# A change to a kernel

A Trainium2 kernel in Tile for eight cores. Each change is traced through the code before it is run; then its result is given, and at the end why.

## The reference

~~~python
import numpy as np
import jax
import jax.numpy as jnp
def _softmax(x, axis=-1):
    return jax.nn.softmax(x, axis=axis)
def _gelu(x):
    return jax.nn.gelu(x, approximate=True)
def _silu(x):
    return jax.nn.silu(x)
def _sigmoid(x):
    return jax.nn.sigmoid(x)
def _layernorm(x, axis=-1, eps=1e-5):
    m = jnp.mean(x, axis=axis, keepdims=True)
    v = jnp.var(x, axis=axis, keepdims=True)
    return (x - m) / jnp.sqrt(v + eps)
def _scatter_add(tgt, idx, src, axis=0):
    return tgt.at[idx].add(src)
def _segment_sum(src, seg, n):
    return jax.ops.segment_sum(src, seg, n)
kernel_name = 'mk_adj_preln_d1_adj_512_981dc4'
def setup_float32(seed: int = 0):
    np.random.seed(seed)
    _w = jnp.asarray
    def _rec_inputs():
        import jax
        import jax.numpy as jnp
        _gk = jax.random.key(0)
        x = 7.22e-05 + 1 * jax.random.normal(jax.random.fold_in(_gk, 1), (16, 1024, 512), jnp.float32)
        _a = jax.random.bernoulli(jax.random.fold_in(_gk, 2), 0.00390625, (16, 1024, 1024))
        _a = jnp.logical_or(_a, jnp.swapaxes(_a, -1, -2))
        _a = jnp.logical_or(_a, jnp.eye(1024, dtype=bool))
        _af = _a.astype(jnp.float32)
        _af = _af * jax.random.uniform(jax.random.fold_in(_gk, 3), (16, 1024, 1024), jnp.float32, 0.05, 1)
        adj = _af
        return x, adj
    x, adj = _rec_inputs()
    def _L0_gnn_setup():
        import jax, jax.numpy as jnp
        import numpy as np
        B, N, D = (8, 2048, 512)
        key = jax.random.key(0)
        ks = jax.random.split(key, 8)
        scale = 0.5 / np.sqrt(D)
        x = jax.random.normal(ks[0], (B, N, D), dtype=jnp.float32)
        adj = jax.random.uniform(ks[1], (B, N, N), dtype=jnp.float32)
        Wq_w = jax.random.normal(ks[2], (D, D), dtype=jnp.float32) * scale
        Wk_w = jax.random.normal(ks[3], (D, D), dtype=jnp.float32) * scale
        Wv_w = jax.random.normal(ks[4], (D, D), dtype=jnp.float32) * scale
        Wq_b = jnp.zeros((D,), dtype=jnp.float32)
        Wk_b = jnp.zeros((D,), dtype=jnp.float32)
        Wv_b = jnp.zeros((D,), dtype=jnp.float32)
        return {'x': x, 'adj': adj, 'Wq_w': Wq_w, 'Wq_b': Wq_b, 'Wk_w': Wk_w, 'Wk_b': Wk_b, 'Wv_w': Wv_w, 'Wv_b': Wv_b}
    _L0_gnn_all = _L0_gnn_setup()
    _L0_gnn_in = {k: v for k, v in _L0_gnn_all.items() if k in ('Wq_w', 'Wq_b', 'Wk_w', 'Wk_b', 'Wv_w', 'Wv_b', )}
    del _L0_gnn_all
    return {
        "x": x,
        "adj": adj,
        "L0_gnn_Wq_w": _L0_gnn_in["Wq_w"],
        "L0_gnn_Wq_b": _L0_gnn_in["Wq_b"],
        "L0_gnn_Wk_w": _L0_gnn_in["Wk_w"],
        "L0_gnn_Wk_b": _L0_gnn_in["Wk_b"],
        "L0_gnn_Wv_w": _L0_gnn_in["Wv_w"],
        "L0_gnn_Wv_b": _L0_gnn_in["Wv_b"],
    }
def reference_float32(x, adj, L0_gnn_Wq_w, L0_gnn_Wq_b, L0_gnn_Wk_w, L0_gnn_Wk_b, L0_gnn_Wv_w, L0_gnn_Wv_b):
    import jax
    import jax.numpy as jnp
    def _L0_gnn_ref(x, adj, Wq_w, Wq_b, Wk_w, Wk_b, Wv_w, Wv_b):
        import jax, jax.numpy as jnp
        import numpy as np
        B, N, D = (8, 2048, 512)
        query = jnp.einsum('bnd,od->bno', x, Wq_w) + Wq_b
        keyt = jnp.einsum('bnd,od->bno', x, Wk_w) + Wk_b
        value = jnp.einsum('bnd,od->bno', x, Wv_w) + Wv_b
        weight = jnp.einsum('bqd,bkd->bqk', query, keyt)
        weight = adj * jnp.exp(weight)
        weight = weight / jnp.sum(weight, axis=2, keepdims=True)
        return jnp.einsum('bqk,bkd->bqd', weight, value)
    h = jnp.maximum(_layernorm(x, axis=-1), 0.0)
    x = x + _L0_gnn_ref(h, adj, L0_gnn_Wq_w, L0_gnn_Wq_b, L0_gnn_Wk_w, L0_gnn_Wk_b, L0_gnn_Wv_w, L0_gnn_Wv_b)
    return x
_drawn_inputs = setup_float32
def setup_float32(seed=0):
    import zlib
    import numpy as np
    out = dict(_drawn_inputs(seed))
    spreads = {'L0_gnn_Wq_b': (0.0, 0.1), 'L0_gnn_Wk_b': (0.0, 0.1), 'L0_gnn_Wv_b': (0.0, 0.1)}
    factors = {}
    for name, (base, spread) in spreads.items():
        noise = np.random.default_rng([zlib.crc32(name.encode()), seed]).standard_normal(out[name].shape)
        drawn = base * np.exp(spread * noise) if base else spread * noise
        out[name] = jnp.asarray(drawn.astype(out[name].dtype))
    for name, factor in factors.items():
        out[name] = (out[name] * factor).astype(out[name].dtype)
    return out
def setup_inputs():
    return {k: jnp.asarray(v).astype(jnp.bfloat16) for k, v in setup_float32(0).items()}
def reference(**inputs):
    out = reference_float32(**{k: v.astype(jnp.float32) for k, v in inputs.items()})
    return jax.tree.map(lambda v: v.astype(jnp.bfloat16), out)
~~~

## The kernel

This version passes the check below.

~~~python
from concourse import mybir, bass
from concourse.libnrt import ArmIdentity
from concourse.kernels.custom_comms.operand import get_peer_info
from concourse.masks import make_identity
BF = mybir.dt.bfloat16
F32 = mybir.dt.float32
ALU = mybir.AluOpType
AF = mybir.ActivationFunctionType
ET = mybir.EngineType
N, D, EPS = 1024, 512, 1e-5
P = "L0_gnn_"
ALL = [list(range(8))]
def input_shard_spec():
    s = ("core_a", "core_b", "hbm")
    return {"x": (s, None, None), "adj": (s, None, None)}
def kernel(tc, ins, outs):
    nc = tc.nc
    x, adj, out = ins["x"], ins["adj"], outs[0]
    ov = out.rearrange("(r b) (t p) d -> r b t p d", r=8, p=128)
    pa = {}
    for k in range(128):
        a = ArmIdentity(k, n=128)
        pa[a.logical] = a.pa
    with (
        tc.tile_pool(name="const", bufs=1) as const,
        tc.tile_pool(name="recvp", bufs=1) as recvp,
        tc.tile_pool(name="work", bufs=2) as work,
        tc.tile_pool(name="small", bufs=4) as small,
        tc.tile_pool(name="psmm", bufs=4, space=bass.MemoryType.PSUM) as psmm,
        tc.tile_pool(name="psu", bufs=2, space=bass.MemoryType.PSUM) as psu,
        tc.tile_pool(name="psr", bufs=2, space=bass.MemoryType.PSUM) as psr,
    ):
        hrT = const.tile([128, 4, 4, 2, 4, 32], BF, name="hrT")
        warm = hrT[:].rearrange("p e c u a s -> p (e c u a s)")[:, 0:512]
        nc.vector.memset(warm, 0.0)
        ident = const.tile([128, 128], BF, name="ident")
        make_identity(nc, ident[:])
        ones = const.tile([128, 1], BF, name="ones")
        nc.vector.memset(ones[:], 1.0)
        epst = const.tile([128, 1], F32, name="epst")
        nc.vector.memset(epst[:], EPS)
        mhalf = const.tile([128, 8], F32, name="mhalf")
        nc.vector.memset(mhalf[:], -0.5)
        wq = const.tile([128, 4, D], BF, name="wq")
        wk = const.tile([128, 4, D], BF, name="wk")
        wv = const.tile([128, 4, D], BF, name="wv")
        bq = const.tile([128, 4], BF, name="bq")
        bv = const.tile([128, D], BF, name="bv")
        x0p = [const.tile([128, 2, D], BF, name=f"x0p{g}") for g in range(4)]
        x1 = const.tile([128, 8, D], BF, name="x1")
        a4 = [[const.tile([128, 16, 256], BF, name=f"a4_{b}_{h}") for h in range(2)] for b in range(2)]
        recv = [recvp.tile([128, 7, D], BF, name=f"recv{k}") for k in range(8)]
        PAIRS = ((0, 1), (2, 3), (4, 5), (6, 7))
        def xt(b, t):
            if b == 1:
                return x1[:, t, :]
            g = next(g for g in range(4) if t in PAIRS[g])
            return x0p[g][:, PAIRS[g].index(t), :]
        xv = x.rearrange("b (t p) d -> b p t d", p=128)
        def load_x0(g):
            t = PAIRS[g][0]
            nc.sync.dma_start(x0p[g][:], xv[0, :, t:t + 2, :])
        def load_a(b, h):
            for q in range(4):
                src = adj[b, h * 512:(h + 1) * 512, q * 256:(q + 1) * 256].rearrange("(p r) c -> r p c", r=32)
                nc.sync.dma_start(a4[b][h][q * 32:(q + 1) * 32], src)
        wqv = ins[P + "Wq_w"].rearrange("(c p) d -> p c d", p=128)
        wkv = ins[P + "Wk_w"].rearrange("(c p) d -> p c d", p=128)
        wvv = ins[P + "Wv_w"].rearrange("(c p) d -> p c d", p=128)
        load_x0(0)
        for c in range(4):
            if c == 1:
                load_x0(1)
            nc.sync.dma_start(wq[:, c, :], wqv[:, c, :])
            nc.sync.dma_start(wk[:, c, :], wkv[:, c, :])
        nc.sync.dma_start(bq[:], ins[P + "Wq_b"].rearrange("(c p) -> p c", p=128))
        load_x0(2)
        load_x0(3)
        nc.sync.dma_start(wv[:], wvv)
        load_a(0, 0)
        nc.sync.dma_start(bv[:], ins[P + "Wv_b"][None, :].to_broadcast([128, D]))
        nc.sync.dma_start(x1[:], xv[1])
        load_a(0, 1)
        load_a(1, 0)
        load_a(1, 1)
        m = const.tile([128, 4, D], BF, name="m")
        wvt = const.tile([128, 4, D], BF, name="wvt")
        cb = const.tile([128, 4], F32, name="cb")
        mv0 = [const.tile([128, 2, 2], F32, name=f"mv0_{g}") for g in range(4)]
        rs0 = [const.tile([128, 2], F32, name=f"rs0_{g}") for g in range(4)]
        mv1 = const.tile([128, 8, 2], F32, name="mv1")
        rs1 = const.tile([128, 8], F32, name="rs1")
        nb1 = const.tile([128, 8], F32, name="nb1")
        hT = [const.tile([128, 4, N], BF, name=f"hT{b}") for b in range(2)]
        bgd = []
        def fill(n):
            for _ in range(n):
                if bgd:
                    bgd.pop(0)()
        def dummies(n):
            ps = psu.tile([128, 512], F32, name="u")
            for _ in range(n):
                nc.tensor.matmul(ps[:], warm[:, 0:128], warm, start=True, stop=True)
        def bn0(st, g, k):
            nc.vector.bn_stats(st[:, k, :], x0p[g][:, k, :])
        def agg0(st, g):
            for k in range(2):
                nc.vector.bn_aggr(mv0[g][:, k, :], st[:, k, :])
        def sqrt0(g):
            nc.scalar.activation(rs0[g][:], mv0[g][:, :, 1], AF.Sqrt, bias=epst[:])
        def stats0(g):
            st = small.tile([128, 2, 6], F32, name="st")
            for k in range(2):
                bn0(st, g, k)
            agg0(st, g)
            sqrt0(g)
        def norm0(g):
            nc.vector.reciprocal(rs0[g][:], rs0[g][:])
            res = []
            for k in range(2):
                hn = small.tile([128, D], BF, name="hn")
                nc.vector.tensor_scalar(hn[:], x0p[g][:, k, :], mv0[g][:, k, 0:1], rs0[g][:, k:k + 1], ALU.subtract, ALU.mult)
                res.append(hn)
            return res
        def transpose_h(T, hn, dve=False):
            hv = hT[0][:].rearrange("p c (t q s) -> p c t q s", t=8, q=4)
            ps = psu.tile([128, 4, 128], BF, name="u")
            for c in range(4):
                nc.tensor.transpose(ps[:, c, :], hn[:, c * 128:(c + 1) * 128], ident[:])
            t0 = (T % 2) * 4
            dst = hv[:, :, t0:t0 + 4, T // 2, :]
            src = ps[:].rearrange("p c (t s) -> p c t s", t=4)
            if dve:
                nc.vector.tensor_scalar(dst, src, 0.0, None, ALU.max)
            else:
                nc.scalar.activation(dst, src, AF.Relu)
        def make_m(pss, ocs):
            for oc in ocs:
                for dc in range(4):
                    nc.tensor.matmul(pss[dc][:], wq[:, oc, dc * 128:(dc + 1) * 128], wk[:, oc, :], start=oc == 0, stop=oc == 3)
        def make_cb():
            ps = psr.tile([128, 4], F32, name="rsum")
            for ec in range(4):
                for oc in range(4):
                    nc.tensor.matmul(ps[:, ec:ec + 1], wk[:, oc, ec * 128:(ec + 1) * 128], bq[:, oc:oc + 1], start=oc == 0, stop=oc == 3)
            nc.scalar.copy(cb[:], ps[:])
        def make_wvt(oc):
            ps = psmm.tile([128, 4, 128], BF, name="mm")
            for dc in range(4):
                nc.tensor.transpose(ps[:, dc, :], wv[:, oc, dc * 128:(dc + 1) * 128], ident[:])
            nc.scalar.copy(wvt[:, :, oc * 128:(oc + 1) * 128], ps[:])
        def make_g(b, gT, ib, nf=0, ecs=((0,), (1,), (2,), (3,)), mid=None):
            hv = hT[b][:].rearrange("p c (t q s) -> p c q t s", t=8, q=4)
            for grp in ecs:
                pss = {}
                for ec in grp:
                    ps = psmm.tile([128, 512], F32, name="mm")
                    pss[ec] = ps
                for dc in range(4):
                    for ec in grp:
                        nc.tensor.matmul(pss[ec][:], m[:, dc, ec * 128:(ec + 1) * 128], hv[:, dc, ib * 2:ib * 2 + 2],
                                         start=dc == 0, stop=dc == 3)
                if mid:
                    mid()
                for ec in grp:
                    nc.scalar.activation(gT[:, ec, ib * 512:(ib + 1) * 512], pss[ec][:], AF.Identity, bias=cb[:, ec:ec + 1])
                    fill(nf)
        def make_v(b, v, ts, nf=0):
            for t in ts:
                ps = psmm.tile([128, D], F32, name="mm")
                for dc in range(4):
                    nc.tensor.matmul(ps[:], hT[b][:, dc, t * 128:(t + 1) * 128], wvt[:, dc, :], start=dc == 0, stop=dc == 3)
                nc.scalar.copy(v[:, t, :], ps[:])
                fill(nf)
        def transpose_a(b, q):
            at = work.tile([128, 8, 256], BF, name="at", bufs=3)
            def one(t):
                src = a4[b][q // 2][:, (q % 2) * 8:(q % 2) * 8 + 8, t * 32:(t + 2) * 32].rearrange("p a (t s) -> p t a s", t=2)
                nc.vector.transpose(at[:, t:t + 2, :].rearrange("p t (a r) -> p t a r", r=32), src)
            for t in range(0, 8, 2):
                bgd.append(lambda t=t: one(t))
            return at
        def scores(b, gT, at, i0, n, nf=1, defer=False):
            w = work.tile([128, 8, n], BF, name="w", bufs=3)
            k = 512 // n
            o = i0 % 256
            for t0 in range(0, 8, k):
                ps = psmm.tile([128, k, n], F32, name="mm")
                for t in range(k):
                    for dc in range(4):
                        nc.tensor.matmul(ps[:, t, :], hT[b][:, dc, (t0 + t) * 128:(t0 + t + 1) * 128], gT[:, dc, i0:i0 + n],
                                         start=dc == 0, stop=dc == 3)
                e = small.tile([128, k, n], BF, name="e", bufs=3)
                nc.scalar.activation(e[:], ps[:], AF.Exp)
                nc.vector.tensor_tensor(w[:, t0:t0 + k, :], e[:], at[:, t0:t0 + k, o:o + n], ALU.mult)
                fill(nf)
            ws = small.tile([128, n], BF, name="ws", bufs=3)
            r4 = at[:, 0:4, o:o + n]
            r2 = at[:, 0:2, o:o + n]
            done = []
            def fin():
                if not done:
                    done.append(1)
                    nc.vector.tensor_tensor(r4, w[:, 0:4, :], w[:, 4:8, :], ALU.add)
                    nc.vector.tensor_tensor(r2, r2, at[:, 2:4, o:o + n], ALU.add)
                    nc.vector.tensor_tensor(ws[:], at[:, 0, o:o + n], at[:, 1, o:o + n], ALU.add)
            if not defer:
                fin()
            return w, ws, fin
        def attend(b, wws, v, i0, n, nf=2, parts=1, after=None):
            w, ws, fin = wws
            fin()
            c = D // parts
            for k in range(n // 128):
                T = i0 // 128 + k
                r = psr.tile([128, 1], F32, name="rsum")
                ri = small.tile([128, 1], F32, name="ri")
                for h in range(parts):
                    u = psu.tile([128, c], F32, name="u")
                    for t in range(8):
                        nc.tensor.matmul(u[:], w[:, t, k * 128:(k + 1) * 128], v[:, t, h * c:(h + 1) * c], start=t == 0, stop=t == 7)
                        if h == 0 and t == (7 if parts == 2 else 3):
                            nc.tensor.matmul(r[:], ws[:, k * 128:(k + 1) * 128], ones[:], start=True, stop=True)
                            nc.vector.reciprocal(ri[:], r[:])
                    xo = xt(b, T)[:, h * c:(h + 1) * c]
                    nc.vector.scalar_tensor_tensor(xo, u[:], ri[:], xo, ALU.mult, ALU.add)
                    if after:
                        after()
                fill(nf)
        def ln1():
            def st1(t):
                st = small.tile([128, 2, 6], F32, name="st")
                for k in range(2):
                    nc.vector.bn_stats(st[:, k, :], x1[:, t + k, :])
                for k in range(2):
                    nc.vector.bn_aggr(mv1[:, t + k, :], st[:, k, :])
            def rs():
                nc.gpsimd.tensor_scalar_add(rs1[:], mv1[:, :, 1], EPS)
                nc.gpsimd.tensor_tensor(rs1[:], rs1[:], mhalf[:], ALU.pow)
                nc.gpsimd.tensor_tensor(nb1[:], mv1[:, :, 0], rs1[:], ALU.mult)
                nc.gpsimd.tensor_scalar_mul(nb1[:], nb1[:], -1.0)
            for t in range(0, 8, 2):
                bgd.append(lambda t=t: st1(t))
            bgd.append(rs)
        def ln1b():
            held = {}
            def nr(t):
                hr = small.tile([128, D], BF, name="hn")
                nc.scalar.activation(hr[:], x1[:, t, :], AF.Relu, bias=nb1[:, t:t + 1], scale=rs1[:, t:t + 1])
                held[t] = hr
            def tr(t):
                nc.vector.transpose(hrT[:, :, :, t % 2, t // 2, :].rearrange("p e c s -> p c e s"),
                                    held.pop(t)[:].rearrange("p (c e s) -> p c e s", c=4, s=32))
            def step(t):
                if t < 8:
                    nr(t)
                    nc.gpsimd.tensor_tensor(x1[:, t, :], x1[:, t, :], bv[:], ALU.add)
                if t > 0:
                    tr(t - 1)
            for t in range(9):
                bgd.append(lambda t=t: step(t))
            bgd.append(shuffle)
        def shuffle():
            dst = hT[1][:].rearrange("p c (u q z) -> p (c u) q z", u=2, q=4)
            src = hrT[:].rearrange("p e c u a s -> p e (c u) (a s)")
            for q in range(4):
                for e in range(4):
                    nc.sync.dma_start(dst[e * 32:(e + 1) * 32, :, q, :], src[q * 32:(q + 1) * 32, e])
        def exchange(b, pieces):
            with tc.collective(replica_groups=ALL, sems=len(pieces), alternate_barrier_sems=True, shared_outs=[r[:] for r in recv]) as cc:
                for arm in tc.SwitchCoreId([ET.Pool, ET.SP], n=128):
                    rank = arm.logical % 8
                    base = arm.logical - rank
                    if rank == 0:
                        cc.wait_entry_barrier(synchronizes=[recv[0][:]])
                        tot = sum(bin(get_peer_info(pa[base + r], pa[base]).peer_dma_mask).count("1") for r in range(1, 8))
                        for s, (k, lo, hi) in enumerate(pieces):
                            nc.sync.dma_start(ov[0, b, k][:, lo:hi], xt(b, k)[:, lo:hi])
                            cc.wait_inc(cc.sems[s], tot, acquire=[recv[k][:, :, lo:hi]])
                            nc.sync.dma_start(ov[1:8, b, k].rearrange("r p d -> p r d")[:, :, lo:hi], recv[k][:, :, lo:hi])
                    else:
                        to = get_peer_info(arm.pa, pa[base])
                        for s, (k, lo, hi) in enumerate(pieces):
                            cc.remote_dma(recv[k][:, rank - 1, lo:hi], xt(b, k)[:, lo:hi], remote_sem=cc.sems[s], pid=to.peer_pid,
                                          routing_id=to.peer_routing_id, dma_engine_mask=to.peer_dma_mask)
        def new_gv():
            return (work.tile([128, 4, N], BF, name="gT", bufs=1), work.tile([128, 8, D], BF, name="v"))
        def add_bv0(g):
            for k in range(2):
                nc.gpsimd.tensor_tensor(x0p[g][:, k, :], x0p[g][:, k, :], bv[:], ALU.add)
        with tc.manual_schedule(engines={ET.PE, ET.DVE, ET.Activation}):
            dummies(7)
            pss = []
            for dc in range(4):
                psm = psmm.tile([128, D], F32, name="mm")
                pss.append(psm)
            make_m(pss, (0, 1))
            stats0(0)
            stats0(1)
            h = norm0(0) + norm0(1)
            transpose_h(0, h[0])
            transpose_h(1, h[1])
            make_m(pss, (2,))
            transpose_h(2, h[2])
            transpose_h(3, h[3])
            make_m(pss, (3,))
            st2 = small.tile([128, 2, 6], F32, name="st")
            bn0(st2, 2, 0)
            nc.vector.tensor_copy(m[:, 0, :], pss[0][:])
            bn0(st2, 2, 1)
            agg0(st2, 2)
            for dc in range(1, 4):
                nc.scalar.copy(m[:, dc, :], pss[dc][:])
            sqrt0(2)
            stats0(3)
            g0, v0 = new_gv()
            h = norm0(2) + norm0(3)
            make_g(0, g0, 0, 0, ((0, 1),), make_cb)
            make_g(0, g0, 0, 0, ((2,),))
            transpose_h(4, h[0], True)
            transpose_h(5, h[1], True)
            make_g(0, g0, 0, 0, ((3,),))
            transpose_h(6, h[2], True)
            transpose_h(7, h[3], True)
            for oc in range(4):
                make_wvt(oc)
            dume = small.tile([128, 1], F32, name="dume", bufs=1)
            nc.scalar.activation(dume[:], epst[:], AF.Exp)
            for g in range(4):
                add_bv0(g)
            at0 = transpose_a(0, 0)
            ln1()
            at1 = transpose_a(0, 1)
            make_g(0, g0, 1, 2)
            ln1b()
            make_v(0, v0, range(8), 1)
            w0 = scores(0, g0, at0, 0, 256, 1)
            w1 = scores(0, g0, at1, 256, 256, 1)
            at2 = transpose_a(0, 2)
            attend(0, w0, v0, 0, 256, 2)
            fill(99)
            at3 = transpose_a(0, 3)
            w2 = scores(0, g0, at2, 512, 256, 0)
            attend(0, w1, v0, 256, 256, 2)
            fill(99)
            w3 = scores(0, g0, at3, 768, 256)
            at0 = transpose_a(1, 0)
            attend(0, w2, v0, 512, 256)
            fill(99)
            g1, v1 = new_gv()
            make_g(1, g1, 0)
            attend(0, w3, v0, 768, 256)
            at1 = transpose_a(1, 1)
            make_g(1, g1, 1, 1)
            exchange(0, [(k, 0, D) for k in range(8)])
            fill(99)
            ats = [at0, at1]
            w = scores(1, g1, at0, 0, 128)
            make_v(1, v1, range(8))
            for T in range(1, 8):
                wn = scores(1, g1, ats[T // 2], T * 128, 128, defer=True)
                if T in (1, 3):
                    ats.append(transpose_a(1, 2 + T // 2))
                attend(1, w, v1, (T - 1) * 128, 128, parts=2 if T == 7 else 1, after=wn[2])
                fill(99)
                w = wn
            attend(1, w, v1, 896, 128, parts=2)
            exchange(1, [(k, 0, D) for k in range(6)] + [(k, lo, lo + 256) for k in (6, 7) for lo in (0, 256)])
~~~

## The check

Each version is built for the chip and then run in the instruction-level simulator with its race detector on. The run must end, and the outputs must be finite and agree with the reference within bounds. A version can fail by a data race, a semaphore race, a deadlock, NaN or inf, wrong values, a read of memory that it has not written, or a refusal by the build. The simulator fills memory that was never written with NaN and refuses most reads of bytes that still belong to an earlier tile. Tile gives a tile its slot at its first write; tiles of one tag take their slots in the order in which the code first writes them, while other ready work may be reordered; a deadlock over slots is found when the kernel is built.

## Change 1, to the kernel above

~~~diff
--- before.py
+++ after.py
@@ -67,12 +67,11 @@
         wqv = ins[P + "Wq_w"].rearrange("(c p) d -> p c d", p=128)
         wkv = ins[P + "Wk_w"].rearrange("(c p) d -> p c d", p=128)
         wvv = ins[P + "Wv_w"].rearrange("(c p) d -> p c d", p=128)
-        load_x0(0)
         for c in range(4):
-            if c == 1:
-                load_x0(1)
             nc.sync.dma_start(wq[:, c, :], wqv[:, c, :])
             nc.sync.dma_start(wk[:, c, :], wkv[:, c, :])
+            if c < 2:
+                load_x0(c)
         nc.sync.dma_start(bq[:], ins[P + "Wq_b"].rearrange("(c p) -> p c", p=128))
         load_x0(2)
         load_x0(3)
@@ -122,9 +121,9 @@
                 nc.vector.tensor_scalar(hn[:], x0p[g][:, k, :], mv0[g][:, k, 0:1], rs0[g][:, k:k + 1], ALU.subtract, ALU.mult)
                 res.append(hn)
             return res
-        def transpose_h(T, hn, dve=False):
+        def transpose_h(T, hn, dve=False, pool=None):
             hv = hT[0][:].rearrange("p c (t q s) -> p c t q s", t=8, q=4)
-            ps = psu.tile([128, 4, 128], BF, name="u")
+            ps = pool.tile([128, 4, 128], BF, name="mm") if pool else psu.tile([128, 4, 128], BF, name="u")
             for c in range(4):
                 nc.tensor.transpose(ps[:, c, :], hn[:, c * 128:(c + 1) * 128], ident[:])
             t0 = (T % 2) * 4
@@ -180,9 +179,9 @@
             for t in range(0, 8, 2):
                 bgd.append(lambda t=t: one(t))
             return at
-        def scores(b, gT, at, i0, n, nf=1, defer=False):
+        def scores(b, gT, at, i0, n, nf=1, defer=False, k=None):
             w = work.tile([128, 8, n], BF, name="w", bufs=3)
-            k = 512 // n
+            k = k or 512 // n
             o = i0 % 256
             for t0 in range(0, 8, k):
                 ps = psmm.tile([128, k, n], F32, name="mm")
@@ -207,25 +206,25 @@
             if not defer:
                 fin()
             return w, ws, fin
-        def attend(b, wws, v, i0, n, nf=2, parts=1, after=None):
+        ris = {}
+        def attend(b, wws, v, i0, n, nf=2, parts=1, hs=None):
             w, ws, fin = wws
-            fin()
             c = D // parts
             for k in range(n // 128):
                 T = i0 // 128 + k
-                r = psr.tile([128, 1], F32, name="rsum")
-                ri = small.tile([128, 1], F32, name="ri")
-                for h in range(parts):
+                for h in hs or range(parts):
                     u = psu.tile([128, c], F32, name="u")
                     for t in range(8):
                         nc.tensor.matmul(u[:], w[:, t, k * 128:(k + 1) * 128], v[:, t, h * c:(h + 1) * c], start=t == 0, stop=t == 7)
                         if h == 0 and t == (7 if parts == 2 else 3):
+                            fin()
+                            r = psr.tile([128, 1], F32, name="rsum")
+                            ri = small.tile([128, 1], F32, name="ri")
+                            ris[b, T] = ri
                             nc.tensor.matmul(r[:], ws[:, k * 128:(k + 1) * 128], ones[:], start=True, stop=True)
                             nc.vector.reciprocal(ri[:], r[:])
                     xo = xt(b, T)[:, h * c:(h + 1) * c]
-                    nc.vector.scalar_tensor_tensor(xo, u[:], ri[:], xo, ALU.mult, ALU.add)
-                    if after:
-                        after()
+                    nc.vector.scalar_tensor_tensor(xo, u[:], ris[b, T][:], xo, ALU.mult, ALU.add)
                 fill(nf)
         def ln1():
             def st1(t):
@@ -274,8 +273,12 @@
                     if rank == 0:
                         cc.wait_entry_barrier(synchronizes=[recv[0][:]])
                         tot = sum(bin(get_peer_info(pa[base + r], pa[base]).peer_dma_mask).count("1") for r in range(1, 8))
+                        lag = {len(pieces) - 3: 2, len(pieces) - 1: 0} if len(pieces) > 8 else {}
+                        own = list(pieces)
                         for s, (k, lo, hi) in enumerate(pieces):
-                            nc.sync.dma_start(ov[0, b, k][:, lo:hi], xt(b, k)[:, lo:hi])
+                            for _ in range(lag.get(s, 1)):
+                                ko, l, h = own.pop(0)
+                                nc.sync.dma_start(ov[0, b, ko][:, l:h], xt(b, ko)[:, l:h])
                             cc.wait_inc(cc.sems[s], tot, acquire=[recv[k][:, :, lo:hi]])
                             nc.sync.dma_start(ov[1:8, b, k].rearrange("r p d -> p r d")[:, :, lo:hi], recv[k][:, :, lo:hi])
                     else:
@@ -289,39 +292,41 @@
             for k in range(2):
                 nc.gpsimd.tensor_tensor(x0p[g][:, k, :], x0p[g][:, k, :], bv[:], ALU.add)
         with tc.manual_schedule(engines={ET.PE, ET.DVE, ET.Activation}):
-            dummies(7)
+            dummies(5)
             pss = []
             for dc in range(4):
                 psm = psmm.tile([128, D], F32, name="mm")
                 pss.append(psm)
-            make_m(pss, (0, 1))
-            stats0(0)
-            stats0(1)
-            h = norm0(0) + norm0(1)
+            make_m(pss, (0, 1, 2))
+            st0 = small.tile([128, 2, 6], F32, name="st")
+            st1 = small.tile([128, 2, 6], F32, name="st")
+            bn0(st0, 0, 0)
+            bn0(st0, 0, 1)
+            agg0(st0, 0)
+            sqrt0(0)
+            bn0(st1, 1, 0)
+            h = norm0(0)
             transpose_h(0, h[0])
             transpose_h(1, h[1])
-            make_m(pss, (2,))
-            transpose_h(2, h[2])
-            transpose_h(3, h[3])
             make_m(pss, (3,))
-            st2 = small.tile([128, 2, 6], F32, name="st")
-            bn0(st2, 2, 0)
-            nc.vector.tensor_copy(m[:, 0, :], pss[0][:])
-            bn0(st2, 2, 1)
-            agg0(st2, 2)
-            for dc in range(1, 4):
+            bn0(st1, 1, 1)
+            agg0(st1, 1)
+            sqrt0(1)
+            h = norm0(1)
+            transpose_h(2, h[0], True)
+            transpose_h(3, h[1], True)
+            for dc in range(4):
                 nc.scalar.copy(m[:, dc, :], pss[dc][:])
-            sqrt0(2)
+            stats0(2)
             stats0(3)
             g0, v0 = new_gv()
             h = norm0(2) + norm0(3)
             make_g(0, g0, 0, 0, ((0, 1),), make_cb)
-            make_g(0, g0, 0, 0, ((2,),))
+            make_g(0, g0, 0, 0, ((2,), (3,)))
             transpose_h(4, h[0], True)
             transpose_h(5, h[1], True)
-            make_g(0, g0, 0, 0, ((3,),))
-            transpose_h(6, h[2], True)
-            transpose_h(7, h[3], True)
+            transpose_h(6, h[2], True, psmm)
+            transpose_h(7, h[3], True, psmm)
             for oc in range(4):
                 make_wvt(oc)
             dume = small.tile([128, 1], F32, name="dume", bufs=1)
@@ -355,14 +360,18 @@
             exchange(0, [(k, 0, D) for k in range(8)])
             fill(99)
             ats = [at0, at1]
-            w = scores(1, g1, at0, 0, 128)
+            wl = [scores(1, g1, at0, 0, 128)]
             make_v(1, v1, range(8))
-            for T in range(1, 8):
-                wn = scores(1, g1, ats[T // 2], T * 128, 128, defer=True)
+            for T in range(1, 6):
+                wl.append(scores(1, g1, ats[T // 2], T * 128, 128))
                 if T in (1, 3):
                     ats.append(transpose_a(1, 2 + T // 2))
-                attend(1, w, v1, (T - 1) * 128, 128, parts=2 if T == 7 else 1, after=wn[2])
+                attend(1, wl[T - 1], v1, (T - 1) * 128, 128)
                 fill(99)
-                w = wn
-            attend(1, w, v1, 896, 128, parts=2)
+            wl.append(scores(1, g1, ats[3], 768, 128))
+            attend(1, wl[5], v1, 640, 128)
+            attend(1, wl[6], v1, 768, 128, parts=2, hs=(0,))
+            wl.append(scores(1, g1, ats[3], 896, 128, defer=True, k=2))
+            attend(1, wl[6], v1, 768, 128, parts=2, hs=(1,))
+            attend(1, wl[7], v1, 896, 128, parts=2)
             exchange(1, [(k, 0, D) for k in range(6)] + [(k, lo, lo + 256) for k in (6, 7) for lo in (0, 256)])
~~~

### Trace

1. Hunks in order.
- Loads: `load_x0(0)` and `load_x0(1)` move behind the `wq`/`wk` chunks 0 and 1. Buffers `x0p[0]`, `x0p[1]`.
- `transpose_h` gains `pool`; with it the PSUM tile has tag "mm" instead of "u".
- `scores` gains `k`, the number of row blocks per PSUM tile.
- `attend`: `fin()` moves into the t loop, `r`/`ri` are made there, `ris[b, T]` keeps `ri`, `hs` selects halves, `after` is gone.
- `exchange`: the own-output DMAs of rank 0 follow `lag`.
- Prologue: five dummies, a new order of statistics, transposes and `m` copies; T=2,3 go to DVE, T=6,7 to `psmm`.
- Tail: list `wl`, non-deferred `scores` for T=1..6, a split attend of T=6, `scores` of T=7 with k=2.

2. Loads. c=0 issues wq0, wk0, x0p[0]; c=1 issues wq1, wk1, x0p[1]; groups 2 and 3 follow as before. Each of the four groups is loaded once, and every reader depends on its tile. Only timing moves.

3. Prologue, "u" slots (2). First writes in order: dummies, T0, T1, T2, T3, T4, T5. T1 needs the dummies' slot, which only PE touched. T2 needs T0's slot, freed by the Relu of T0 on Activation; T3 needs T1's. Does Activation reach those Relus? Its order is sqrt0(0), Relu T0, Relu T1, sqrt0(1), four `m` copies. sqrt0(0) needs `agg0(st0, 0)` and the earlier memset of `epst`, and the Relus need PE transposes placed before `make_m(pss, (3,))`. No backward wait. T4 and T5 need T2 and T3 freed by DVE `tensor_scalar`, which DVE holds before `stats0(2)`. Closed.

4. DVE order in the prologue: bn/agg of group 0, `bn0(st1, 1, 0)`, norm0(0), `bn0(st1, 1, 1)`, agg, norm0(1), max of T2 and T3, then stats0(2), stats0(3), norm0(2), norm0(3). norm0(1) waits on sqrt0(1), which sits behind the two Relus. Those wait on PE transposes of `h[0]`, `h[1]` from norm0(0), earlier on DVE. PE before them runs only `make_m(0,1,2)`, waiting on loads. norm0(2) waits on sqrt0(2), behind the `m` copies, behind `make_m` of oc=3; PE reaches that without DVE beyond norm0(0). No cycle.

5. "hn" has 4 slots: two from norm0(0), two from norm0(1), then four from groups 2 and 3. The fifth needs the T0 transpose finished, the eighth the T3 transpose; all four precede `make_g` on PE. "st" also has 4: st0, st1, groups 2 and 3; ln1's later tiles reuse them after aggregation. The outer name `st1` does not disturb `ln1`, whose nested `def st1(t)` is local there.

6. Are hT columns present for the first `make_g`? It reads `hv[:, dc, 0:2]`, q=0 and 1. `transpose_h` writes q = T // 2, with t 0..3 or 4..7 by T % 2. T=0..3 fill exactly q=0,1, all before the `make_g` lines. `m[:, 0..3]` is now copied by Activation in one loop, all four chunks, before use. `cb` is copied inside `mid`, ahead of the Identity activations that read it.

7. "mm" slots (4). pss0..3, ec0, ec1, ec2, ec3, T6, T7, wvt0... ec0 needs pss0 copied; `make_m` uses oc=0 start and oc=3 stop, split (0,1,2) then (3), still one group per separate bank. T6 takes ec0's slot after its Identity, T7 ec1's; wvt0 takes ec2's, wvt2 takes T6's after the DVE max. DVE reaches those after T4, T5, whose transposes precede on PE. The tile is [128,4,128] BF, 1 KiB within a bank. The operation is a read of bf16 PSUM by VectorE, which the Trainium skill's PSUM page permits at element alignment. Bits: the next user, a transpose or a matmul with start=True, overwrites regardless of what the old owner left. Closed.

8. `attend` in batch 0: n=256, k=0 and 1, parts=1. `hs or range(parts)` gives h=0. At t=3 `fin()` returns without effect because `scores` already ran it; `r` and `ri` are made, `ris[0,T]` stored, then u completes and `ris[0,T][:]` is read after its reciprocal. The `r` matmul lies between t=3 and t=4 of u's group. Does its start=True clear u's bits? `r` comes from `psr` and `u` from `psu`: different banks, so no.

9. `ris` and `wl` keep Python handles to old tiles. Could that pin slots? Releases depend on accessors, and the old code held w0..w3 as four names with bufs=3. "ri" has 4 slots; T=6's `ri` is read again in hs=(1,), and between the two calls only `scores` runs, making no `ri`. It still belongs to T=6.

10. Tail indices. T=1 uses ats[0] and appends q=2; T=2,3 use ats[1], T=3 appends q=3; T=4,5 use ats[2]; 768 and 896 use ats[3]. The four strip transposes are emptied by `fill` and `fill(99)` before those reads. For the q=3 tile the "at" slot is that of q=0, whose last access is `fin` of T=1, now inside `scores`, before T=3.

11. In-place tree: `fin` of even T writes at columns 0:128, o = i0 % 256, while odd T reads 128:256. T=6's `fin` cannot spoil T=7. T=7's `fin` runs after all its multiplies, at t=7 of attend h=0. The needed `ws` is written before the `r` matmul that reads it.

12. "w" slots (3): w5, w6 and w7 at the end. w7 takes w4's slot, read last by attend(4) at T=5. w3's slot goes to w6, after attend(3) at T=4. "ws" first writes keep T order, with ws7 last. Closed.

13. k=2, n=128: t0 = 0,2,4,6 and t = 0,1 cover all eight blocks. The PSUM tile is 1 KiB, and groups in a bank run one after another, so a later first matmul clears bits only of finished groups. `e` is [128,2,128], within the tag's largest; its 3 slots recycle after each DVE multiply.

14. Engine orders around the split: PE has attend6 h0, scores7, attend6 h1, attend7 h0, `r`, h1. DVE has recip6, stt h0, four multiplies, stt h1, fin7, recip7, two stt. Each DVE item needs PE work placed no later than its counterpart. u slots: u6h0, u6h1, u7h0, u7h1, each freed by the stt two back. No cycle. Halves: T=6 lo uses columns 0:256, hi uses 256:512; each is updated once.

15. `lag` for eight pieces is {}; one own DMA each. For ten: {7: 2, 9: 0}. s=0..6 pop seven, s=7 pops (6,256,512) and (7,0,256), s=8 pops (7,256,512), s=9 pops none: ten in all, and `own` is never popped empty. Rank 0 now needs its own T=7 values before waiting on sems[7], but those come from its local attend, which waits on no remote rank. Senders still index s by `pieces`, so the counts `tot` match. The local names `l, h` do not collide with a later use.

16. Nothing found fails. The riskiest new access is the read of `ris[1, 6]` by the hs=(1,) call after `scores` of T=7; it closes because `ris[b, T] = ri` is set at h=0 and no "ri" tile is made between. The other sensitive place, T6/T7 in `psmm`, closes by the slot order of step 7. The forecast is a pass.

Verdict before the run: it passes the check (chance of passing: 89 in 100).

### Result

The version passed the check.

## Why change 1 passed

A near version gave wrong values:

~~~text
AssertionError: relative error 1.086798e-01 > 2e-2
assert 0.1086798237527566 < 0.02
~~~

From that version to this one:

~~~diff
--- before.py
+++ after.py
@@ -274,15 +274,12 @@
                         cc.wait_entry_barrier(synchronizes=[recv[0][:]])
                         tot = sum(bin(get_peer_info(pa[base + r], pa[base]).peer_dma_mask).count("1") for r in range(1, 8))
+                        lag = {len(pieces) - 3: 2, len(pieces) - 1: 0} if len(pieces) > 8 else {}
                         own = list(pieces)
-                        def put_own(n):
-                            for k, lo, hi in own[:n]:
-                                nc.sync.dma_start(ov[0, b, k][:, lo:hi], xt(b, k)[:, lo:hi])
-                            del own[:n]
-                        put_own(1)
                         for s, (k, lo, hi) in enumerate(pieces):
+                            for _ in range(lag.get(s, 1)):
+                                ko, l, h = own.pop(0)
+                                nc.sync.dma_start(ov[0, b, ko][:, l:h], xt(b, ko)[:, l:h])
                             cc.wait_inc(cc.sems[s], tot, acquire=[recv[k][:, :, lo:hi]])
                             nc.sync.dma_start(ov[1:8, b, k].rearrange("r p d -> p r d")[:, :, lo:hi], recv[k][:, :, lo:hi])
-                            if k < 6 or hi < D:
-                                put_own(1)
                     else:
                         to = get_peer_info(arm.pa, pa[base])
~~~

The place most easily broken is rank 0's store of its own tiles: every entry of `pieces` must reach `ov[0, b, ...]` exactly once. The rule comes from the code. `own.pop(0)` runs `lag.get(s, 1)` times per piece. For eight pieces `lag` is `{}`, so eight pops. For ten it is `{7: 2, 9: 0}`: seven pops at s=0..6, two at s=7, one at s=8, none at s=9, ten in all.

The near version stored once before the loop and then only under `if k < 6 or hi < D`. In exchange 0, k=6 and k=7 have hi=512, so there are 1+6=7 stores and `(7, 0, D)` is lost. In exchange 1 there are 1+6+1+1=9 stores and `(7, 256, 512)` is lost.

The lost stores cover 128·512+128·256=98304 of 16·1024·512=8388608 output elements. If those bytes read as zero and the measure is a norm ratio, the error is about sqrt(0.0117)=0.108, close to the printed 1.086798e-01. Zero start and norm ratio are likely, not printed: the message names no region, and it reports a finite error although unwritten memory is said to be NaN-filled.

Send and receive counts do not differ between the two versions. That a chip agrees is not run.

The trace in hindsight. Step 15 decided it: its count of ten pops for ten pieces, and one store per piece for eight, is exactly what the near version lacked.

One phrase there is loose: "before waiting on sems[7]". `cc.wait_inc` executes nothing at that point; the later DMA that reads `recv[k]` carries the wait, and the code writes that DMA after the two own stores of s=7. Its finding on stores is unaffected. Step 4 says that PE runs "only `make_m(0,1,2)`" before the first transposes; `dummies(5)` runs there too, but it waits only on the memset of `warm`, so the order still closes.

Step 16 ranked `ris[1, 6]` and the `psmm` transposes as riskiest; both closures recount correctly, and the pass agrees with the slot orders of steps 3, 7, 10, 12 and 14. It settles nothing about timing on a chip.

To carry over. When a change decouples a store list from the loop over it, count the stores for every call's piece list, here both eight and ten, and match each entry to exactly one store.
